# A change to a kernel

A Trainium2 kernel in raw Bass. Each change is traced through the code before it is run; then its result is given, and at the end why.

## The kernel

This version passes the check below. Parts that the changes do not touch are left out, as marked.

~~~python
from contextlib import ExitStack
import concourse.bass as bass
from concourse import mybir
F32 = mybir.dt.float32
I32 = mybir.dt.int32
U32 = mybir.dt.uint32
ALU = mybir.AluOpType
ACT = mybir.ActivationFunctionType
AX_X = mybir.AxisListType.X
P = 128
CHUNK = 4
SLOTS = 2
PASS = CHUNK * SLOTS
MASKED = -1000000000.0
# ... lines 15 to 21 stand in the diff
    GROUPS = B // P
    H0, H1 = a_w0.shape[1], a_w1.shape[1]
    M0, M1 = m_w0.shape[1], m_w1.shape[1]
    T //= 2
    PASSES = T // PASS
    COLS = CHUNK * P
    ONE0 = 96
    ONE1 = 64
    W = E + 1
    assert user_table.shape[0] == N and artist_table.shape[0] == N
    assert 2 * E == P and T % PASS == 0 and H0 <= ONE0 and H1 < ONE1 and M1 == ONE1
    with ExitStack() as ctx:
        def sb(name, shape, dt=F32):
            return ctx.enter_context(nc.sbuf_tensor(name, shape, dt))
        def ps(name, shape):
            return ctx.enter_context(nc.psum_tensor(name, shape, F32))
        def sem(name):
# ... lines 39 to 68 stand in the diff
        w_q = sb("w_q", [E + 1, H0])
        w_diff_lo = sb("w_diff_lo", [E, H0])
        w_1 = sb("w_1", [ONE0 + 1, H1])
        w_2 = sb("w_2", [ONE1 + 1, 1])
        slopes = sb("slopes", [P, 4])
        coslopes = sb("coslopes", [P, 4])
        mw_0 = sb("mw_0", [P, 2, M0])
        mb_0 = sb("mb_0", [M0, 1])
        mw_1 = sb("mw_1", [M0, M1])
        mb_1 = sb("mb_1", [M1, 1])
        mw_2 = sb("mw_2", [M1 + 1, 1])
        head_idx = sb("head_idx", [P, META], I32)
        head = sb("head", [P, 3, E])
        q_cur = sb("q_cur", [P, E])
        q_t = sb("q_t", [E + 1, P])
        left = sb("left", [P, 1])
        inv_sum = sb("inv_sum", [P, 1])
        feat = sb("feat", [P, GROUPS, 4 * E])
        stage = [sb(f"stage{k}", [P, 2 * CHUNK], I32) for k in range(SLOTS)]
        got = [sb(f"got{k}", [P, 2, CHUNK, E]) for k in range(SLOTS)]
        keys = [sb(f"keys{k}", [P, CHUNK + 1, P + 1]) for k in range(SLOTS)]
        keys_t = [sb(f"keys_t{k}", [P, COLS]) for k in range(SLOTS)]
        neg_0 = [sb(f"neg_0{k}", [H0, COLS]) for k in range(SLOTS)]
        hid_0 = [sb(f"hid_0{k}", [ONE0 + 1, COLS]) for k in range(SLOTS)]
        neg_1 = [sb(f"neg_1{k}", [H1, COLS]) for k in range(SLOTS)]
        hid_1 = [sb(f"hid_1{k}", [ONE1 + 1, COLS]) for k in range(SLOTS)]
        place = [sb(f"place{k}", [P, CHUNK]) for k in range(SLOTS)]
        open_ = [sb(f"open{k}", [P, CHUNK]) for k in range(SLOTS)]
        score = [sb(f"score{k}", [P, CHUNK + 1]) for k in range(SLOTS)]
# ... lines 98 to 124 stand in the diff
        s_zeroed = sem("s_zeroed")
        s_weights = sem("s_weights")
        s_wprep = sem("s_wprep")
# ... lines 128 to 135 stand in the diff
        s_state = sem("s_state")
        s_left = sem("s_left")
        s_inv = sem("s_inv")
        s_group = sem("s_group")
        s_stage = sems("s_stage")
        s_got = sems("s_got")
        s_summed = sems("s_summed")
# ... lines 143 to 150 left out
        s_hid1 = sems("s_hid1")
        s_l2 = sems("s_l2")
        s_open = sems("s_open")
        s_masked = sems("s_masked")
        s_max = sems("s_max")
        s_below = sems("s_below")
# ... lines 157 to 204 stand in the diff
                          allow_small_or_imprecise_dtypes=True).then_inc(s_const, 1)
            pool.memset(ident[:, :], 0.0).then_inc(s_const, 1)
# ... lines 207 to 224 stand in the diff
                    in_=row_sb[:, j, :], in_offset=None).then_inc(s_scattered, 16)
            head_loads, turn, loads = (pool.alloc_register(name) for name in ("head_loads", "turn", "loads"))
            for register in (head_loads, turn, loads):
                pool.reg_mov(register, 0)
            pool.wait_ge(s_planned, 1)
            with pool.Fori(0, GROUPS) as g:
                first, end = passes(pool, g)
                pool.reg_add(head_loads, head_loads, 16)
                pool.wait_ge(s_planned, 1)
                pool.wait_ge(s_head_idx, head_loads)
                for n, (table, col) in enumerate(((user_table, 1), (tag_table, 2), (artist_table, 3))):
                    pool.indirect_dma_start(
                        out=head[:, n, :], out_offset=None, in_=table,
                        in_offset=bass.IndirectOffsetOnAxis(ap=head_idx[:, col:col + 1].bitcast(U32), axis=0)) \
                        .then_inc(s_head, 16)
                with pool.Fori(first, end) as i:
                    pool.reg_add(turn, turn, 1)
                    pool.reg_add(loads, loads, 16)
                    for k in range(SLOTS):
                        pool.wait_ge(s_planned, 1)
                        pool.wait_ge(s_stage[k], loads)
                        pool.wait_ge(s_summed[k], turn)
                        for n, table in enumerate((tag_table, artist_table)):
                            for t in range(CHUNK):
                                c = n * CHUNK + t
                                pool.indirect_dma_start(
                                    out=got[k][:, n, t, :], out_offset=None, in_=table,
# ... lines 252 to 259 stand in the diff
            pool.wait_ge(s_out, 16 * GROUPS)
        @block.scalar
        def _(act):
            act.wait_ge(s_zeroed, 1)
            loads = [
                (w_keys[0:E, :], a_w0[3 * E:4 * E, :]), (w_keys[E:P, :], a_w0[E:2 * E, :]),
                (w_diff_hi[E:P, :], a_w0[2 * E:3 * E, :]), (w_diff_lo[:, :], a_w0[2 * E:3 * E, :]),
                (w_q[0:E, :], a_w0[0:E, :]), (w_q[E:E + 1, :], a_b0),
                (w_1[0:H0, :], a_w1), (w_1[ONE0:ONE0 + 1, :], a_b1),
                (w_2[0:H1, :], a_w2), (w_2[ONE1:ONE1 + 1, :], a_b2),
                (mw_0[:, :, :], m_w0.rearrange("(h k) n -> k h n", h=2)), (mw_1[:, :], m_w1),
                (mw_2[0:M1, :], m_w2), (mw_2[M1:M1 + 1, :], m_b2),
                (mb_0[:, :], m_b0), (mb_1[:, :], m_b1),
            ]
            for dst, src in loads:
# ... lines 275 to 280 stand in the diff
            def relu0(k, i):
                act.wait_ge(s_l0[k], i + 1)
                act.activation(neg_0[k][:, :], p_0[k][0:H0, :], ACT.Relu, scale=-1.0).then_inc(s_neg0[k], 1)
            def relu1(k, i):
                act.wait_ge(s_l1[k], i + 1)
                act.activation(neg_1[k][:, :], p_1[k][0:H1, :], ACT.Relu, scale=-1.0).then_inc(s_neg1[k], 1)
            def exp(k, i):
                act.wait_ge(s_below[k], i + 1)
                act.activation(prob[k][:, :], below[k][:, :], ACT.Exp).then_inc(s_prob[k], 1)
            def step(k, i, before):
                if before:
                    relu1(*before)
                turn(k, i)
# ... lines 294 to 326 stand in the diff
            def turn(k, i):
                pe.wait_ge(s_keys[k], i + 1)
                for t in range(CHUNK):
                    mm = pe.transpose(p_t[k][:, t * P:(t + 1) * P], keys[k][:, t, 0:P], ident[:, :])
                mm.then_inc(s_turned[k], 1)
            def layer0(k, i):
                pe.matmul(p_0[k][0:H0, :], w_q[:, :], q_t[:, :].unsqueeze(1).broadcast_to([E + 1, CHUNK, P]),
                          start=True, stop=False)
                pe.wait_ge(s_keys_t[k], i + 1)
                pe.matmul(p_0[k][0:H0, :], w_keys[:, :], keys_t[k][:, :],
                          start=False, stop=True).then_inc(s_l0[k], 1)
            def layer1(k, i):
                pe.wait_ge(s_hid0[k], i + 1)
                pe.matmul(p_1[k][0:H1, :], w_1[:, :], hid_0[k][:, :], start=True, stop=True).then_inc(s_l1[k], 1)
            def layer2(k, i):
                pe.wait_ge(s_hid1[k], i + 1)
                for t in range(CHUNK):
                    c = k * CHUNK + t
                    mm = pe.matmul(p_s[:, c:c + 1], hid_1[k][:, t * P:(t + 1) * P], w_2[:, :],
                                   start=True, stop=True)
                mm.then_inc(s_l2[k], 1)
            def step(k, i, before):
                turn(k, i)
                if before:
# ... lines 351 to 393 stand in the diff
                ins = dve.memset(tile[:, :], 0.0)
# ... lines 395 to 449 stand in the diff
                rows_ = keys[k][:, 0:CHUNK, :]
                dve.wait_ge(s_got[k], (i + 1) * (16 * 2 * CHUNK))
                dve.tensor_tensor(rows_[:, :, E:P], got[k][:, 0, :, :], got[k][:, 1, :, :], ALU.add) \
                    .then_inc(s_summed[k], 1)
                dve.wait_ge(s_summed[k], i + 2)
                dve.tensor_tensor(rows_[:, :, 0:E], rows_[:, :, E:P],
                                  q_cur[:, :].unsqueeze(1).broadcast_to([P, CHUNK, E]), ALU.mult) \
                    .then_inc(s_keys[k], 1)
            def prelu(hid, neg, x, coslope, done):
                dve.scalar_tensor_tensor(hid, neg, coslope, x, ALU.mult, ALU.add).then_inc(done, 1)
            def prelu0(k, i):
                dve.wait_ge(s_neg0[k], i + 1)
                prelu(hid_0[k][0:H0, :], neg_0[k][:, :], p_0[k][0:H0, :], coslopes[0:H0, 0:1], s_hid0[k])
            def prelu1(k, i):
                dve.wait_ge(s_neg1[k], i + 1)
                prelu(hid_1[k][0:H1, :], neg_1[k][:, :], p_1[k][0:H1, :], coslopes[0:H1, 1:2], s_hid1[k])
            def scores(k, i):
                o = 1 - k
                dve.tensor_scalar(open_[k][:, :], place[k][:, :], left[:, 0:1], HUGE, ALU.is_lt, ALU.mult) \
                    .then_inc(s_open[k], 1)
                dve.wait_ge(s_l2[k], i + 1)
                dve.wait_ge(s_open[k], i + 1)
                dve.scalar_tensor_tensor(score[k][:, 0:CHUNK], open_[k][:, :], MASKED,
                                         p_s[:, k * CHUNK:(k + 1) * CHUNK], ALU.add, ALU.min) \
                    .then_inc(s_masked[k], 1)
                if k == SLOTS - 1:
                    dve.tensor_scalar(left[:, :], left[:, :], -float(PASS), None, ALU.add).then_inc(s_left, 1)
                dve.wait_ge(s_masked[k], i + 1)
                dve.tensor_reduce(score[o][:, CHUNK:CHUNK + 1], score[k][:, :], AX_X, ALU.max) \
                    .then_inc(s_max[k], 1)
                dve.wait_ge(s_max[k], i + 1)
                dve.tensor_scalar(below[k][:, :], score[k][:, :], score[o][:, CHUNK:CHUNK + 1], None,
                                  ALU.subtract).then_inc(s_below[k], 1)
            def weigh(k, i):
                o = 1 - k
                dve.wait_ge(s_prob[k], i + 1)
                dve.wait_ge(s_sum[o], i + 1)
                if k == SLOTS - 1:
                    dve.wait_ge(s_left, i + 1)
                dve.tensor_tensor(part[k][:, :, :], keys[k][:, :, E:P + 1],
                                  prob[k][:, :].unsqueeze(2).broadcast_to([P, CHUNK + 1, W]), ALU.mult) \
                    .then_inc(s_part[k], 1)
                dve.wait_ge(s_part[k], i + 1)
                dve.tensor_reduce(keys[o][:, CHUNK, E:P + 1], part[k][:, :, :].rearrange("p t e -> p e t"),
                                  AX_X, ALU.add).then_inc(s_sum[k], 1)
            def step(k, i, before):
                fill(k, i)
                if before:
                    prelu1(*before)
                    scores(*before)
# ... lines 500 to 549 stand in the diff
    from concourse.bass_utils import run_bass_kernel_spmd as run
    x = {name: np.asarray(a) for name, a in inputs.items()}
    tags, artists = x["r_hist_tags"], x["r_hist_artists"]
    B, T = tags.shape
    hist = np.stack([tags.reshape(B, T // CHUNK, CHUNK), artists.reshape(B, T // CHUNK, CHUNK)], axis=2)
    own = np.stack([x["r_seq_lengths"], x["r_user_id"], x["r_target_tag"], x["r_target_artist"],
                    np.arange(B, dtype=np.int32)] + [np.zeros(B, np.int32)] * (META - 5), axis=1)
    arrays = {
        "lengths": x["r_seq_lengths"],
        "rows": np.concatenate([hist.reshape(B, 2 * T), own], axis=1),
        "user_table": x["L0_rec_user_table"], "tag_table": x["L0_rec_tag_table"],
        "artist_table": x["L0_rec_artist_table"],
    }
    for net in ("att", "mlp"):
        for n in range(3):
            arrays[f"{net}_w{n}"] = x[f"L0_rec_{net}_w{n}"].T
            arrays[f"{net}_b{n}"] = x[f"L0_rec_{net}_b{n}"]
            arrays[f"{net}_b{n}"] = arrays[f"{net}_b{n}"][:, None] if net == "mlp" and n < 2 \
                else arrays[f"{net}_b{n}"][None, :]
            if n < 2:
                arrays[f"{net}_a{n}"] = x[f"L0_rec_{net}_a{n}"]
    nc = bacc.Bacc("TRN2", target_bir_lowering=False, num_devices=1)
# ... lines 572 to 579 stand in the diff
~~~

## The check

Each version is built for the chip and then run in the instruction-level simulator with its race detector on. The run must end, and the outputs must be finite and agree with the reference within bounds. A version can fail by a data race, a semaphore race, a deadlock, NaN or inf, wrong values, a read of memory that it has not written, or a refusal by the build. The simulator fills memory that was never written with NaN and refuses most reads of bytes that still belong to an earlier tile. The race detector takes semaphore waits and drains, with what follows from them, as order. Queue order serves between TensorE's matmuls and transposes, except in the row-tile case below; on another engine it does not order a compute instruction's write after an earlier compute instruction's read, whatever the distance. It also counts as data races, when nothing orders them, two engines on one PSUM bank and 32-partition quadrant, reads included; two matmuls from different row tiles of one tiling mode into one bank and quadrant; and two Pool instructions in which different Q7 cores both read or both write the same 16 partitions, the cores being counted from each operand's start partition. A wait on an engine's compute instruction covers its earlier compute instructions. Most reads of SBUF or PSUM bytes last written under another tensor's name are refused, padding included.

## Change 1, to the kernel above

~~~diff
--- before.py
+++ after.py
@@ -15,7 +15,7 @@
 HUGE = 3.0e38
 META = 8
 def program(nc, lengths, rows, user_table, tag_table, artist_table, a_w0, a_b0, a_a0, a_w1, a_b1, a_a1,
-            a_w2, a_b2, m_w0, m_b0, m_a0, m_w1, m_b1, m_a1, m_w2, m_b2, sorted_rows, out):
+            a_w2, a_b2, m_w0, m_b0, m_a0, m_w1, m_b1, m_a1, m_w2, m_b2, keys_dram, sorted_rows, out):
     B, ROW = rows.shape
     T = ROW - META
     N, E = tag_table.shape
@@ -39,30 +39,33 @@
             return ctx.enter_context(nc.semaphore(name))
         def sems(name):
             return [sem(f"{name}{k}") for k in range(SLOTS)]
-        len_row = sb("len_row", [P, B], I32)
         len_own = sb("len_own", [P, GROUPS], I32)
-        tie_row = sb("tie_row", [P, B])
         tie_own = sb("tie_own", [P, GROUPS])
+        full_own = sb("full_own", [P, GROUPS])
+        walk_own = sb("walk_own", [P, GROUPS])
+        key_own = sb("key_own", [P, GROUPS])
+        neg_key = sb("neg_key", [P, GROUPS])
         key_row = sb("key_row", [P, B])
-        key_own = sb("key_own", [P, GROUPS])
-        full_row = sb("full_row", [P, B])
-        full_own = sb("full_own", [P, GROUPS])
         beats = sb("beats", [P, B])
+        signs = sb("signs", [P, B])
+        sign_sum = sb("sign_sum", [P, GROUPS])
         rank_f = sb("rank_f", [P, GROUPS])
         rank = sb("rank", [P, GROUPS], U32)
         row_sb = sb("row_sb", [P, GROUPS, ROW], I32)
-        wrap = sb("wrap", [P, ROW], I32)
-        lead = sb("lead", [1, GROUPS], I32)
-        lead_f = sb("lead_f", [1, GROUPS])
-        lead_full = sb("lead_full", [1, GROUPS])
-        pass_start = sb("pass_start", [1, PASSES])
+        wrap = sb("wrap", [P, GROUPS, ROW], I32)
+        perm = sb("perm", [P, GROUPS], I32)
+        pass_start = sb("pass_start", [P, PASSES])
+        walks = sb("walks", [P, PASSES, GROUPS])
+        walk_sum = sb("walk_sum", [P, PASSES])
+        ones = sb("ones", [P, 1])
+        group_start = sb("group_start", [1, GROUPS])
+        users_in = sb("users_in", [1, PASSES])
         pass_used = sb("pass_used", [1, GROUPS, PASSES])
         n_pass = sb("n_pass", [1, GROUPS])
         zeros16 = sb("zeros16", [1, GROUPS])
         spare = sb("spare", [1, 8])
         pass_end = sb("pass_end", [1, GROUPS])
         first_pass = sb("first_pass", [1, GROUPS + 1], I32)
-        perm = sb("perm", [P, GROUPS], I32)
         ident = sb("ident", [P, P])
         w_keys = sb("w_keys", [P, H0])
         w_diff_hi = sb("w_diff_hi", [P, H0])
@@ -98,27 +101,35 @@
         below = [sb(f"below{k}", [P, CHUNK + 1]) for k in range(SLOTS)]
         prob = [sb(f"prob{k}", [P, CHUNK + 1]) for k in range(SLOTS)]
         part = [sb(f"part{k}", [P, CHUNK + 1, W]) for k in range(SLOTS)]
-        feat_t = sb("feat_t", [P, 2, COLS])
-        mx_0 = sb("mx_0", [M0, COLS])
-        mneg_0 = sb("mneg_0", [M0, COLS])
-        mhid_0 = sb("mhid_0", [M0, COLS])
-        mx_1 = sb("mx_1", [M1, COLS])
-        mneg_1 = sb("mneg_1", [M1, COLS])
-        mhid_1 = sb("mhid_1", [M1 + 1, COLS])
+        feat_t = [sb(f"feat_t{k}", [P, 2, COLS]) for k in range(2)]
+        mx_0 = [sb(f"mx_0{k}", [M0, COLS]) for k in range(2)]
+        mneg_0 = [sb(f"mneg_0{k}", [M0, COLS]) for k in range(2)]
+        mhid_0 = [sb(f"mhid_0{k}", [M0, COLS]) for k in range(2)]
+        mx_1 = [sb(f"mx_1{k}", [M1, COLS]) for k in range(2)]
+        mneg_1 = [sb(f"mneg_1{k}", [M1, COLS]) for k in range(2)]
+        mhid_1 = [sb(f"mhid_1{k}", [M1 + 1, COLS]) for k in range(2)]
         result = sb("result", [P, GROUPS])
         p_t = [ps(f"p_t{k}", [P, COLS]) for k in range(SLOTS)]
         p_0 = [ps(f"p_0{k}", [P, COLS]) for k in range(SLOTS)]
         p_1 = [ps(f"p_1{k}", [P, COLS]) for k in range(SLOTS)]
         p_s = ps("p_s", [P, COLS])
         p_q = ps("p_q", [P, COLS])
+        p_m = [p_s, p_q, *p_t]
         s_len = sem("s_len")
         s_rows = sem("s_rows")
         s_const = sem("s_const")
         s_key = sem("s_key")
+        s_own_keys = sem("s_own_keys")
+        s_key_out = sem("s_key_out")
+        s_key_row = sem("s_key_row")
+        s_walk_sum = sem("s_walk_sum")
+        s_users_in = sem("s_users_in")
+        s_beats = sem("s_beats")
+        s_signs = sem("s_signs")
         s_rank = sem("s_rank")
-        s_clamp = sem("s_clamp")
+        s_wrap = sem("s_wrap")
+        s_clamped = sem("s_clamped")
         s_scattered = sem("s_scattered")
-        s_lead = sem("s_lead")
         s_plan = sem("s_plan")
         s_planned = sem("s_planned")
         s_perm = sem("s_perm")
@@ -128,8 +139,8 @@
         s_ones = sem("s_ones")
         s_head_idx = sem("s_head_idx")
         s_head = sem("s_head")
+        s_taken = sem("s_taken")
         s_head_used = sem("s_head_used")
-        s_head_sent = sem("s_head_sent")
         s_q_cur = sem("s_q_cur")
         s_q_turned = sem("s_q_turned")
         s_q_t = sem("s_q_t")
@@ -157,48 +168,81 @@
         s_prob = sems("s_prob")
         s_part = sems("s_part")
         s_sum = sems("s_sum")
-        s_mlp_pe = sem("s_mlp_pe")
-        s_mlp_act = sem("s_mlp_act")
-        s_mlp_dve = sem("s_mlp_dve")
+        s_feat_t = sem("s_feat_t")
+        s_feat_sb = sem("s_feat_sb")
+        s_m0 = sem("s_m0")
+        s_mx0 = sem("s_mx0")
+        s_mneg0 = sem("s_mneg0")
+        s_mhid0 = sem("s_mhid0")
+        s_m1 = sem("s_m1")
+        s_mx1 = sem("s_mx1")
+        s_mneg1 = sem("s_mneg1")
+        s_mhid1 = sem("s_mhid1")
+        s_m2 = sem("s_m2")
         s_result = sem("s_result")
         s_out = sem("s_out")
-        NW = 17
+        BATCHES = B // COLS
+        assert BATCHES == len(p_m)
+        HALF = GROUPS // 2
+        CLAMPS = [(0, GROUPS, 2 * T + 1, 2 * T + 4), (0, HALF, 0, 2 * T), (HALF, GROUPS, 0, 2 * T)]
         block = ctx.enter_context(nc.Block())
         def passes(eng, g):
             a = eng.value_load(first_pass[0:1, bass.ds(g, 1)], min_val=0, max_val=GROUPS * PASSES)
             b = eng.value_load(first_pass[0:1, bass.ds(g + 1, 1)], min_val=0, max_val=GROUPS * PASSES)
             return a, b
+        def first_end(eng):
+            return eng.value_load(first_pass[0:1, 1:2], min_val=2, max_val=PASSES)
         @block.sync
         def _(sp):
-            sp.dma_start(len_row[:, :], lengths.partition_broadcast(P)).then_inc(s_len, 16)
             sp.dma_start(len_own[:, :], lengths.rearrange("(p j) -> p j", p=P)).then_inc(s_len, 16)
             sp.dma_start(row_sb[:, :, :], rows.rearrange("(p j) c -> p j c", p=P)).then_inc(s_rows, 16)
+            sp.wait_ge(s_own_keys, 1)
+            sp.dma_start(keys_dram.rearrange("(p j) -> p j", p=P), key_own[:, :]).then_inc(s_key_out, 16)
+            sp.wait_ge(s_key_out, 16)
+            sp.dma_start(key_row[:, :], keys_dram.partition_broadcast(P)).then_inc(s_key_row, 16)
             sp.wait_ge(s_scattered, 16 * GROUPS)
-            by_group = sorted_rows.rearrange("(g p) c -> p g c", p=P)
-            with nc.allow_non_contiguous_dma(reason="one word per group"):
-                sp.dma_start(lead[:, :], by_group[0:1, :, 2 * T]).then_inc(s_lead, 16)
-                sp.dma_start(perm[:, :], by_group[:, :, 2 * T + 4]).then_inc(s_perm, 16)
             sp.wait_ge(s_planned, 1)
-            with sp.Fori(0, GROUPS) as g:
-                first, end = passes(sp, g)
-                sp.wait_ge(s_head_used, g + 1)
+            heads, landed = (sp.alloc_register(name) for name in ("heads", "landed"))
+            sp.reg_mov(heads, 0)
+            sp.reg_mov(landed, 0)
+            def load_head(g, again):
+                sp.reg_add(heads, heads, 1)
+                sp.wait_ge(s_planned, 1)
+                sp.wait_ge(s_head_used, heads)
+                if again:
+                    sp.wait_ge(s_got[0], landed)
                 sp.dma_start(head_idx[:, :], sorted_rows[bass.ds(g * P, P), 2 * T:2 * T + META]) \
                     .then_inc(s_head_idx, 16)
-                with sp.Fori(first, end) as i:
-                    at = nc.s_assert_within((i - first) * (2 * PASS), 0, (PASSES - 1) * (2 * PASS))
-                    for k in range(SLOTS):
-                        sp.wait_ge(s_summed[k], i + 1)
-                        sp.dma_start(stage[k][:, :],
-                                     sorted_rows[bass.ds(g * P, P),
-                                                 bass.ds(at + 2 * CHUNK * k, 2 * CHUNK)]) \
-                            .then_inc(s_stage[k], 16)
+            def load_stage(g, col, waits):
+                for k in range(SLOTS):
+                    if k in waits:
+                        sp.wait_ge(s_planned, 1)
+                        sp.wait_ge(s_got[k], landed)
+                    sp.dma_start(stage[k][:, :],
+                                 sorted_rows[bass.ds(g * P, P), bass.ds(col + 2 * CHUNK * k, 2 * CHUNK)]) \
+                        .then_inc(s_stage[k], 16)
+                sp.reg_add(landed, landed, 16 * 2 * CHUNK)
+            def group(g, first, end):
+                again = not isinstance(first, int)
+                load_head(g, again)
+                load_stage(g, 0, range(1, SLOTS) if again else ())
+                with sp.Fori(first + 1, end) as i:
+                    load_stage(g, nc.s_assert_within((i - first) * (2 * PASS), 2 * PASS, (PASSES - 1) * (2 * PASS),
+                               skip_runtime_bounds_check_because="a group has at most PASSES passes"),
+                               range(SLOTS))
+            group(0, 0, first_end(sp))
+            with nc.allow_non_contiguous_dma(reason="one word per user, once"):
+                sp.dma_start(perm[:, :], sorted_rows.rearrange("(g p) c -> p g c", p=P)[:, :, 2 * T + 4]) \
+                    .then_inc(s_perm, 16)
+            with sp.Fori(1, GROUPS) as g:
+                group(g, *passes(sp, g))
         @block.gpsimd
         def _(pool):
-            pool.iota(tie_row[:, :], [[-1, B]], base=B - 1, channel_multiplier=0,
-                      allow_small_or_imprecise_dtypes=True).then_inc(s_const, 1)
             pool.iota(tie_own[:, :], [[-1, GROUPS]], base=B - 1, channel_multiplier=-GROUPS,
                       allow_small_or_imprecise_dtypes=True).then_inc(s_const, 1)
             pool.iota(pass_start[:, :], [[PASS, PASSES]], base=0, channel_multiplier=0,
+                      allow_small_or_imprecise_dtypes=True).then_inc(s_const, 1)
+            pool.iota(group_start[:, :], [[P, GROUPS]], base=0, channel_multiplier=0,
                       allow_small_or_imprecise_dtypes=True).then_inc(s_const, 1)
             for k in range(SLOTS):
                 pool.iota(place[k][:, :], [[1, CHUNK]], base=CHUNK * k, channel_multiplier=0,
@@ -207,18 +251,8 @@
             pool.wait_ge(s_const, 6)
             pool.affine_select(out=ident[:, :], in_=ident[:, :], compare_op=ALU.not_equal, fill=1.0,
                                base=0, pattern=[[-1, P]], channel_multiplier=1).then_inc(s_const, 1)
-            pool.wait_ge(s_rows, 16)
-            for j in range(GROUPS):
-                for n, (lo, hi) in enumerate(((0, 2 * T), (2 * T + 1, 2 * T + 4))):
-                    x, y = row_sb[:, j, lo:hi], wrap[:, lo:hi]
-                    at = 3 * (2 * j + n)
-                    pool.tensor_scalar(y, x, 0.0, float(N), ALU.is_lt, ALU.mult).then_inc(s_clamp, 1)
-                    pool.wait_ge(s_clamp, at + 1)
-                    pool.tensor_tensor(x, x, y, ALU.add).then_inc(s_clamp, 1)
-                    pool.wait_ge(s_clamp, at + 2)
-                    pool.tensor_scalar(x, x, 0.0, float(N - 1), ALU.max, ALU.min).then_inc(s_clamp, 1)
-            pool.wait_ge(s_clamp, 6 * GROUPS)
             pool.wait_ge(s_rank, 1)
+            pool.wait_ge(s_clamped, 3)
             for j in range(GROUPS):
                 pool.indirect_dma_start(
                     out=sorted_rows, out_offset=bass.IndirectOffsetOnAxis(ap=rank[:, j:j + 1], axis=0),
@@ -252,8 +286,9 @@
                                     in_offset=bass.IndirectOffsetOnAxis(
                                         ap=stage[k][:, c:c + 1].bitcast(U32), axis=0)).then_inc(s_got[k], 16)
             pool.wait_ge(s_perm, 16)
-            pool.wait_ge(s_result, 1)
             for g in range(GROUPS):
+                if g % CHUNK == 0:
+                    pool.wait_ge(s_result, g // CHUNK + 1)
                 pool.indirect_dma_start(
                     out=out, out_offset=bass.IndirectOffsetOnAxis(ap=perm[:, g:g + 1].bitcast(U32), axis=0),
                     in_=result[:, g:g + 1], in_offset=None).then_inc(s_out, 16)
@@ -275,6 +310,16 @@
                 act.dma_start(dst, src).then_inc(s_weights, 16)
             for n, a in enumerate((a_a0, a_a1, m_a0, m_a1)):
                 act.dma_start(slopes[:, n:n + 1], a.partition_broadcast(P)).then_inc(s_weights, 16)
+            act.wait_ge(s_key_row, 16)
+            act.wait_ge(s_own_keys, 2)
+            for j in range(HALF, GROUPS):
+                if j > HALF:
+                    act.wait_ge(s_signs, j - HALF)
+                act.activation(signs[:, :], key_row[:, :], ACT.Sign, bias=neg_key[:, j:j + 1],
+                               accum_out=sign_sum[:, j:j + 1]).then_inc(s_signs, 1)
+            for n, (j0, j1, lo, hi) in enumerate(CLAMPS):
+                act.wait_ge(s_wrap, 2 * n + 2)
+                act.activation(row_sb[:, j0:j1, lo:hi], row_sb[:, j0:j1, lo:hi], ACT.Relu).then_inc(s_clamped, 1)
             def turn(k, i):
                 act.wait_ge(s_turned[k], i + 1)
                 act.activation(keys_t[k][:, :], p_t[k][:, :], ACT.Copy).then_inc(s_keys_t[k], 1)
@@ -294,33 +339,48 @@
                 if before:
                     exp(*before)
                 relu0(k, i)
-            act.wait_ge(s_planned, 1)
-            with act.Fori(0, GROUPS) as g:
-                first, end = passes(act, g)
+            def group(g, first, end, before):
+                if before:
+                    relu1(*before)
                 act.wait_ge(s_q_turned, g + 1)
                 act.activation(q_t[0:E, :], p_q[0:E, 0:P], ACT.Copy).then_inc(s_q_t, 1)
-                step(0, first, None)
+                turn(0, first)
+                if before:
+                    exp(*before)
+                relu0(0, first)
                 step(1, first, (0, first))
                 with act.Fori(first + 1, end) as i:
                     step(0, i, (1, i - 1))
                     step(1, i, (0, i))
-                relu1(1, end - 1)
-                exp(1, end - 1)
-            n_pe = n_dve = 0
-            for b in range(B // COLS):
+            act.wait_ge(s_planned, 1)
+            group(0, 0, first_end(act), None)
+            with act.Fori(1, GROUPS) as g:
+                first, end = passes(act, g)
+                group(g, first, end, (1, first - 1))
+            end = act.value_load(first_pass[0:1, GROUPS:GROUPS + 1], min_val=2, max_val=GROUPS * PASSES)
+            relu1(1, end - 1)
+            exp(1, end - 1)
+            def features(b):
                 for h in range(2):
-                    n_pe += 1
-                    act.wait_ge(s_mlp_pe, n_pe)
-                    act.activation(feat_t[:, h, :], p_t[h][:, :], ACT.Copy).then_inc(s_mlp_act, 1)
-                for neg, x in ((mneg_0, mx_0), (mneg_1, mx_1)):
-                    act.wait_ge(s_mlp_dve, n_dve + 1)
-                    act.activation(neg[:, :], x[:, :], ACT.Relu, scale=-1.0).then_inc(s_mlp_act, 1)
-                    n_dve += 2
-                n_pe += 3
-            act.wait_ge(s_mlp_pe, n_pe)
-            act.activation(result[:, :], p_s[:, 0:GROUPS], ACT.Sigmoid).then_inc(s_result, 1)
+                    act.wait_ge(s_feat_t, 2 * b + h + 1)
+                    act.activation(feat_t[b % 2][:, h, :], p_t[h][:, :], ACT.Copy).then_inc(s_feat_sb, 1)
+            for b in range(BATCHES):
+                if b == 0:
+                    features(b)
+                act.wait_ge(s_mx0, b + 1)
+                act.activation(mneg_0[b % 2][:, :], mx_0[b % 2][:, :], ACT.Relu, scale=-1.0).then_inc(s_mneg0, 1)
+                if b + 1 < BATCHES:
+                    features(b + 1)
+                act.wait_ge(s_mx1, b + 1)
+                act.activation(mneg_1[b % 2][:, :], mx_1[b % 2][:, :], ACT.Relu, scale=-1.0).then_inc(s_mneg1, 1)
+            for b in range(BATCHES):
+                act.wait_ge(s_m2, b + 1)
+                act.activation(result[:, b * CHUNK:(b + 1) * CHUNK], p_m[b][:, 0:CHUNK], ACT.Sigmoid) \
+                    .then_inc(s_result, 1)
         @block.tensor
         def _(pe):
+            pe.wait_ge(s_walk_sum, 1)
+            pe.matmul(p_q[0:1, 0:PASSES], ones[:, :], walk_sum[:, :], start=True, stop=True).then_inc(s_users_in, 1)
             pe.wait_ge(s_const, 7)
             pe.wait_ge(s_wprep, 2)
             pe.wait_ge(s_ones, 1)
@@ -351,43 +411,55 @@
                     layer2(*before)
                 layer0(k, i)
                 layer1(k, i)
-            pe.wait_ge(s_planned, 1)
-            with pe.Fori(0, GROUPS) as g:
-                first, end = passes(pe, g)
+            def group(g, first, end, before):
                 pe.wait_ge(s_planned, 1)
                 pe.wait_ge(s_q_cur, g + 1)
                 pe.transpose(p_q[0:E, 0:P], q_cur[:, :], ident[:, :]).then_inc(s_q_turned, 1)
+                turn(0, first)
+                if before:
+                    layer2(*before)
                 pe.wait_ge(s_q_t, g + 1)
-                step(0, first, None)
+                layer0(0, first)
+                layer1(0, first)
                 step(1, first, (0, first))
                 with pe.Fori(first + 1, end) as i:
                     step(0, i, (1, i - 1))
                     step(1, i, (0, i))
-                layer2(1, end - 1)
-            pe.wait_ge(s_group, GROUPS + 1)
-            n_act = n_dve = 0
-            for b in range(B // COLS):
+            pe.wait_ge(s_planned, 1)
+            group(0, 0, first_end(pe), None)
+            with pe.Fori(1, GROUPS) as g:
+                first, end = passes(pe, g)
+                group(g, first, end, (1, first - 1))
+            end = pe.value_load(first_pass[0:1, GROUPS:GROUPS + 1], min_val=2, max_val=GROUPS * PASSES)
+            layer2(1, end - 1)
+            def features(b):
+                if b:
+                    pe.wait_ge(s_feat_sb, 2 * b)
                 for h in range(2):
                     for g in range(CHUNK):
                         mm = pe.transpose(p_t[h][:, g * P:(g + 1) * P],
                                           feat[:, b * CHUNK + g, h * P:(h + 1) * P], ident[:, :])
-                    mm.then_inc(s_mlp_pe, 1)
-                n_act += 2
-                pe.wait_ge(s_mlp_act, n_act)
+                    mm.then_inc(s_feat_t, 1)
+            pe.wait_ge(s_group, GROUPS)
+            features(0)
+            for b in range(BATCHES):
+                pe.wait_ge(s_feat_sb, 2 * b + 2)
                 for h in range(2):
-                    mm = pe.matmul(p_0[0][0:M0, :], mw_0[:, h, :], feat_t[:, h, :], start=h == 0, stop=h == 1)
-                mm.then_inc(s_mlp_pe, 1)
-                n_dve += 2
-                pe.wait_ge(s_mlp_dve, n_dve)
-                pe.matmul(p_1[0][0:M1, :], mw_1[:, :], mhid_0[:, :], start=True, stop=True).then_inc(s_mlp_pe, 1)
-                n_dve += 2
-                pe.wait_ge(s_mlp_dve, n_dve)
-                n_act += 2
+                    mm = pe.matmul(p_0[b % 2][0:M0, :], mw_0[:, h, :], feat_t[b % 2][:, h, :],
+                                   start=h == 0, stop=h == 1)
+                mm.then_inc(s_m0, 1)
+                if b + 1 < BATCHES:
+                    if b + 2 == BATCHES:
+                        pe.wait_ge(s_group, GROUPS + 1)
+                    features(b + 1)
+                pe.wait_ge(s_mhid0, b + 1)
+                pe.matmul(p_1[b % 2][0:M1, :], mw_1[:, :], mhid_0[b % 2][:, :], start=True, stop=True) \
+                    .then_inc(s_m1, 1)
+                pe.wait_ge(s_mhid1, b + 1)
                 for g in range(CHUNK):
-                    c = b * CHUNK + g
-                    mm = pe.matmul(p_s[:, c:c + 1], mhid_1[:, g * P:(g + 1) * P], mw_2[:, :],
+                    mm = pe.matmul(p_m[b][:, g:g + 1], mhid_1[b % 2][:, g * P:(g + 1) * P], mw_2[:, :],
                                    start=True, stop=True)
-                mm.then_inc(s_mlp_pe, 1)
+                mm.then_inc(s_m2, 1)
         @block.vector
         def _(dve):
             for tile in (w_1, w_2, hid_0[0], hid_0[1], hid_1[0], hid_1[1]):
@@ -395,55 +467,66 @@
             ins.then_inc(s_zeroed, 1)
             dve.wait_ge(s_zeroed, 1)
             for tile, row in ((hid_0[0], ONE0), (hid_0[1], ONE0), (hid_1[0], ONE1), (hid_1[1], ONE1),
-                              (q_t, E), (mhid_1, M1)):
+                              (q_t, E), (mhid_1[0], M1), (mhid_1[1], M1)):
                 dve.memset(tile[row:row + 1, :], 1.0)
             for k in range(SLOTS):
                 dve.memset(keys[k][:, :, P:P + 1], 1.0)
+            dve.memset(ones[:, :], 1.0)
             dve.memset(zeros16[:, :], 0.0).then_inc(s_ones, 1)
-            dve.wait_ge(s_len, 32)
-            dve.wait_ge(s_const, 5)
-            n = 0
-            for ln, full, tie, key in ((len_row, full_row, tie_row, key_row), (len_own, full_own, tie_own, key_own)):
-                dve.tensor_scalar(full[:, :], ln[:, :], 0.0, float(T), ALU.is_le, ALU.mult).then_inc(s_key, 1)
-                dve.tensor_scalar(key[:, :], ln[:, :], 0.0, float(T), ALU.max, ALU.min).then_inc(s_key, 1)
-                n += 2
-                dve.wait_ge(s_key, n)
-                dve.tensor_tensor(full[:, :], full[:, :], key[:, :], ALU.add).then_inc(s_key, 1)
-                n += 1
-                dve.wait_ge(s_key, n)
-                dve.scalar_tensor_tensor(key[:, :], full[:, :], float(B), tie[:, :], ALU.mult, ALU.add) \
-                    .then_inc(s_key, 1)
-                n += 1
-            dve.wait_ge(s_key, n)
-            for j in range(GROUPS):
+            dve.wait_ge(s_len, 16)
+            dve.wait_ge(s_const, 3)
+            dve.tensor_scalar(full_own[:, :], len_own[:, :], 0.0, float(T), ALU.is_le, ALU.mult).then_inc(s_key, 1)
+            dve.tensor_scalar(walk_own[:, :], len_own[:, :], 0.0, float(T), ALU.max, ALU.min).then_inc(s_key, 1)
+            dve.wait_ge(s_key, 2)
+            dve.tensor_tensor(walk_own[:, :], full_own[:, :], walk_own[:, :], ALU.add).then_inc(s_key, 1)
+            dve.wait_ge(s_key, 3)
+            dve.scalar_tensor_tensor(key_own[:, :], walk_own[:, :], float(B), tie_own[:, :], ALU.mult, ALU.add) \
+                .then_inc(s_own_keys, 1)
+            dve.wait_ge(s_own_keys, 1)
+            dve.tensor_scalar(neg_key[:, :], key_own[:, :], -1.0, None, ALU.mult).then_inc(s_own_keys, 1)
+            dve.tensor_tensor(walks[:, :, :], walk_own[:, :].unsqueeze(1).broadcast_to([P, PASSES, GROUPS]),
+                              pass_start[:, :].unsqueeze(2).broadcast_to([P, PASSES, GROUPS]), ALU.is_gt) \
+                .then_inc(s_plan, 1)
+            dve.wait_ge(s_plan, 1)
+            dve.wait_ge(s_ones, 1)
+            dve.tensor_reduce(walk_sum[:, :], walks[:, :, :], AX_X, ALU.add).then_inc(s_walk_sum, 1)
+            dve.wait_ge(s_users_in, 1)
+            dve.tensor_copy(users_in[:, :], p_q[0:1, 0:PASSES]).then_inc(s_plan, 1)
+            dve.wait_ge(s_plan, 2)
+            dve.tensor_tensor(pass_used[:, :, :], users_in[:, :].unsqueeze(1).broadcast_to([1, GROUPS, PASSES]),
+                              group_start[:, :].unsqueeze(2).broadcast_to([1, GROUPS, PASSES]), ALU.is_gt) \
+                .then_inc(s_plan, 1)
+            dve.wait_ge(s_plan, 3)
+            dve.tensor_reduce(n_pass[:, :], pass_used[:, :, :], AX_X, ALU.add).then_inc(s_plan, 1)
+            dve.wait_ge(s_plan, 4)
+            dve.tensor_scalar(n_pass[:, :], n_pass[:, :], 2.0, None, ALU.max).then_inc(s_plan, 1)
+            dve.memset(first_pass[:, 0:1], 0).then_inc(s_plan, 1)
+            dve.wait_ge(s_plan, 6)
+            dve.tensor_tensor_scan(pass_end[:, :], n_pass[:, :], zeros16[:, :], 0.0, ALU.add, ALU.add) \
+                .then_inc(s_plan, 1)
+            dve.wait_ge(s_plan, 7)
+            dve.tensor_copy(first_pass[:, 1:GROUPS + 1], pass_end[:, :]).then_inc(s_planned, 1)
+            dve.wait_ge(s_key_row, 16)
+            for j in range(HALF):
+                if j:
+                    dve.wait_ge(s_beats, j)
                 dve.tensor_scalar(beats[:, :], key_row[:, :], key_own[:, j:j + 1], 0.0, ALU.is_gt, ALU.add,
-                                  accum_out=rank_f[:, j:j + 1]).then_inc(s_key, 1)
-                n += 1
-                dve.wait_ge(s_key, n)
+                                  accum_out=rank_f[:, j:j + 1]).then_inc(s_beats, 1)
+            dve.wait_ge(s_rows, 16)
+            for n, (j0, j1, lo, hi) in enumerate(CLAMPS):
+                x, y = row_sb[:, j0:j1, lo:hi], wrap[:, j0:j1, lo:hi]
+                dve.tensor_scalar(y, x, 0.0, float(N), ALU.is_lt, ALU.mult).then_inc(s_wrap, 1)
+                dve.wait_ge(s_wrap, 2 * n + 1)
+                dve.scalar_tensor_tensor(x, x, float(N - 1), y, ALU.min, ALU.add).then_inc(s_wrap, 1)
+            dve.wait_ge(s_signs, GROUPS - HALF)
+            dve.tensor_scalar(rank_f[:, HALF:GROUPS], sign_sum[:, HALF:GROUPS], float(B - 1), 0.5,
+                              ALU.add, ALU.mult).then_inc(s_beats, 1)
+            dve.wait_ge(s_beats, HALF + 1)
             dve.tensor_copy(rank[:, :], rank_f[:, :]).then_inc(s_rank, 1)
             dve.wait_ge(s_weights, 16 * 20)
             dve.tensor_tensor(w_keys[E:P, :], w_keys[E:P, :], w_diff_hi[E:P, :], ALU.subtract).then_inc(s_wprep, 1)
             dve.tensor_tensor(w_q[0:E, :], w_q[0:E, :], w_diff_lo[:, :], ALU.add).then_inc(s_wprep, 1)
             dve.tensor_scalar(coslopes[:, :], slopes[:, :], -1.0, 1.0, ALU.mult, ALU.add).then_inc(s_wprep, 1)
-            dve.wait_ge(s_lead, 16)
-            dve.tensor_scalar(lead_full[:, :], lead[:, :], 0.0, float(T), ALU.is_le, ALU.mult).then_inc(s_plan, 1)
-            dve.tensor_scalar(lead_f[:, :], lead[:, :], 0.0, float(T), ALU.max, ALU.min).then_inc(s_plan, 1)
-            dve.wait_ge(s_plan, 2)
-            dve.tensor_tensor(lead_f[:, :], lead_f[:, :], lead_full[:, :], ALU.add).then_inc(s_plan, 1)
-            dve.wait_ge(s_plan, 3)
-            dve.tensor_tensor(pass_used[:, :, :], lead_f[:, :].unsqueeze(2).broadcast_to([1, GROUPS, PASSES]),
-                              pass_start[:, :].unsqueeze(1).broadcast_to([1, GROUPS, PASSES]), ALU.is_gt) \
-                .then_inc(s_plan, 1)
-            dve.wait_ge(s_plan, 4)
-            dve.tensor_reduce(n_pass[:, :], pass_used[:, :, :], AX_X, ALU.add).then_inc(s_plan, 1)
-            dve.wait_ge(s_plan, 5)
-            dve.tensor_scalar(n_pass[:, :], n_pass[:, :], 2.0, None, ALU.max).then_inc(s_plan, 1)
-            dve.memset(first_pass[:, 0:1], 0).then_inc(s_plan, 1)
-            dve.wait_ge(s_plan, 7)
-            dve.tensor_tensor_scan(pass_end[:, :], n_pass[:, :], zeros16[:, :], 0.0, ALU.add, ALU.add) \
-                .then_inc(s_plan, 1)
-            dve.wait_ge(s_plan, 8)
-            dve.tensor_copy(first_pass[:, 1:GROUPS + 1], pass_end[:, :]).then_inc(s_planned, 1)
             for n, ahead in enumerate((s_head_used, s_group, s_sum[1], *s_summed)):
                 dve.memset(spare[:, n:n + 1], 0.0).then_inc(ahead, 1)
             def fill(k, i):
@@ -500,50 +583,59 @@
                 prelu0(k, i)
                 if before:
                     weigh(*before)
-            dve.wait_ge(s_planned, 1)
-            with dve.Fori(0, GROUPS) as g:
-                first, end = passes(dve, g)
-                dve.wait_ge(s_head_idx, (g + 1) * 16)
-                dve.wait_ge(s_head, (g + 1) * (16 * 3))
-                dve.tensor_copy(q_cur[:, :], head[:, 1, :]).then_inc(s_q_cur, 1)
-                dve.tensor_copy(left[:, :], head_idx[:, 0:1]).then_inc(s_state, 1)
-                dve.memset(score[0][:, CHUNK:CHUNK + 1], -HUGE).then_inc(s_state, 1)
-                dve.wait_ge(s_group, g + 1)
-                dve.memset(keys[0][:, CHUNK, E:P + 1], 0.0).then_inc(s_state, 1)
-                dve.tensor_copy(feat[:, bass.ds(g, 1), 0:3 * E].rearrange("p a b -> p (a b)"),
-                                head[:, :, :].rearrange("p a b -> p (a b)")).then_inc(s_head_used, 1)
-                dve.wait_ge(s_q_cur, g + 1)
-                dve.wait_ge(s_state, (g + 1) * 3)
-                step(0, first, None)
-                step(1, first, (0, first))
-                with dve.Fori(first + 1, end) as i:
-                    step(0, i, (1, i - 1))
-                    step(1, i, (0, i))
-                prelu1(1, end - 1)
-                scores(1, end - 1)
-                weigh(1, end - 1)
+            def finish(g, end):
                 dve.wait_ge(s_sum[1], end + 1)
                 dve.reciprocal(inv_sum[:, :], keys[0][:, CHUNK, P:P + 1]).then_inc(s_inv, 1)
                 dve.wait_ge(s_inv, g + 1)
                 dve.tensor_scalar(feat[:, bass.ds(g, 1), 3 * E:4 * E].rearrange("p a b -> p (a b)"),
                                   keys[0][:, CHUNK, E:P], inv_sum[:, 0:1], None, ALU.mult).then_inc(s_group, 1)
-            n_pe = n_act = n_dve = 0
-            for b in range(B // COLS):
-                n_pe += 2
-                n_act += 2
-                for x, xs, neg, hid, bias, cos in (
-                        (p_0[0][0:M0, :], mx_0, mneg_0, mhid_0, mb_0, coslopes[0:M0, 2:3]),
-                        (p_1[0][0:M1, :], mx_1, mneg_1, mhid_1, mb_1, coslopes[0:M1, 3:4])):
-                    n_pe += 1
-                    n_act += 1
-                    dve.wait_ge(s_mlp_pe, n_pe)
-                    dve.tensor_scalar(xs[:, :], x, bias[:, 0:1], None, ALU.add).then_inc(s_mlp_dve, 1)
-                    n_dve += 1
-                    dve.wait_ge(s_mlp_dve, n_dve)
-                    dve.wait_ge(s_mlp_act, n_act)
-                    prelu(hid[0:xs.shape[0], :], neg[:, :], xs[:, :], cos, s_mlp_dve)
-                    n_dve += 1
-                n_pe += 1
+            def group(g, first, end, before):
+                dve.wait_ge(s_head, (g + 1) * (16 * 3))
+                dve.tensor_copy(q_cur[:, :], head[:, 1, :]).then_inc(s_q_cur, 1)
+                dve.tensor_copy(feat[:, bass.ds(g, 1), 0:3 * E].rearrange("p a b -> p (a b)"),
+                                head[:, :, :].rearrange("p a b -> p (a b)")).then_inc(s_taken, 1)
+                dve.wait_ge(s_q_cur, g + 1)
+                fill(0, first)
+                if before:
+                    prelu1(*before)
+                    scores(*before)
+                prelu0(0, first)
+                if before:
+                    weigh(*before)
+                    finish(g - 1, first)
+                dve.wait_ge(s_group, g + 1)
+                dve.wait_ge(s_taken, g + 1)
+                dve.memset(score[0][:, CHUNK:CHUNK + 1], -HUGE).then_inc(s_state, 1)
+                dve.memset(keys[0][:, CHUNK, E:P + 1], 0.0).then_inc(s_state, 1)
+                dve.wait_ge(s_head_idx, (g + 1) * 16)
+                dve.tensor_copy(left[:, :], head_idx[:, 0:1]).then_inc(s_head_used, 1)
+                dve.wait_ge(s_state, (g + 1) * 2)
+                dve.wait_ge(s_head_used, g + 2)
+                step(1, first, (0, first))
+                with dve.Fori(first + 1, end) as i:
+                    step(0, i, (1, i - 1))
+                    step(1, i, (0, i))
+            dve.wait_ge(s_planned, 1)
+            group(0, 0, first_end(dve), None)
+            with dve.Fori(1, GROUPS) as g:
+                first, end = passes(dve, g)
+                group(g, first, end, (1, first - 1))
+            end = dve.value_load(first_pass[0:1, GROUPS:GROUPS + 1], min_val=2, max_val=GROUPS * PASSES)
+            prelu1(1, end - 1)
+            scores(1, end - 1)
+            weigh(1, end - 1)
+            finish(GROUPS - 1, end)
+            for b in range(BATCHES):
+                for x, xs, neg, hid, bias, cos, s_x, s_xs, s_neg, s_hid in (
+                        (p_0, mx_0, mneg_0, mhid_0, mb_0, coslopes[0:M0, 2:3], s_m0, s_mx0, s_mneg0, s_mhid0),
+                        (p_1, mx_1, mneg_1, mhid_1, mb_1, coslopes[0:M1, 3:4], s_m1, s_mx1, s_mneg1, s_mhid1)):
+                    m = xs[0].shape[0]
+                    dve.wait_ge(s_x, b + 1)
+                    dve.tensor_scalar(xs[b % 2][:, :], x[b % 2][0:m, :], bias[:, 0:1], None, ALU.add) \
+                        .then_inc(s_xs, 1)
+                    dve.wait_ge(s_xs, b + 1)
+                    dve.wait_ge(s_neg, b + 1)
+                    prelu(hid[b % 2][0:m, :], neg[b % 2][:, :], xs[b % 2][:, :], cos, s_hid)
 def kernel(**inputs):
     import numpy as np
     import concourse.bacc as bacc
@@ -572,8 +664,10 @@
     arrays = {name: np.ascontiguousarray(a) for name, a in arrays.items()}
     t = {name: nc.dram_tensor(name, a.shape, mybir.dt.from_np(a.dtype), kind="ExternalInput").ap()
          for name, a in arrays.items()}
+    keys_dram = nc.dram_tensor("keys_dram", (B,), F32, kind="Internal").ap()
     sorted_rows = nc.dram_tensor("sorted_rows", arrays["rows"].shape, I32, kind="Internal").ap()
     out = nc.dram_tensor("out", (B, 1), F32, kind="ExternalOutput").ap()
     net = [t[f"{n}_{p}"] for n in ("att", "mlp") for p in ("w0", "b0", "a0", "w1", "b1", "a1", "w2", "b2")]
-    program(nc, t["lengths"], t["rows"], t["user_table"], t["tag_table"], t["artist_table"], *net, sorted_rows, out)
+    program(nc, t["lengths"], t["rows"], t["user_table"], t["tag_table"], t["artist_table"], *net,
+            keys_dram, sorted_rows, out)
     return run(nc, [arrays], core_ids=[0]).results[0]["out"].reshape(B)
~~~

### Trace

1. Hunks in order.
- Signature and tensors: `keys_dram` is added; `len_row`, `tie_row`, `full_row`, `lead*` go. `signs`, `sign_sum`, `walks`, `walk_sum`, `ones`, `users_in`, `group_start`, `neg_key` arrive; `wrap` grows to [P, GROUPS, ROW].
- MLP buffers are doubled; `p_m = [p_s, p_q, *p_t]` reuses four of the eight banks.
- Semaphores: `s_mlp_*` are split per stage; `s_taken`, `s_beats`, `s_signs`, `s_wrap`, `s_clamped` and others are new.
- SP: key round trip through DRAM, and stage loads that wait on `s_got` instead of `s_summed`.
- Pool: the clamps move to DVE and ACT. The output scatter goes in four parts.
- ACT, PE, DVE: half the ranks by Sign, a plan from counts, groups joined without a drain, a pipelined MLP.

2. Are the constants consistent? Pool increments `s_const` for `tie_own`, `pass_start`, `group_start`, two `place` iotas and the `ident` memset: 6, then `affine_select` gives 7. DVE's `wait_ge(s_const, 3)` covers exactly the three iotas that its keys and plan read. `assert BATCHES == len(p_m)` needs B = 2048, so GROUPS = 16 and HALF = 8, which agrees with the name `zeros16`.

3. The plan. `walk_own` is written after `s_key` 2 and read after `s_key` 3. `walks` raises `s_plan` to 1 and `walk_sum` follows. `ones` is set before `s_ones`, for which DVE waits before it raises `s_walk_sum`, so PE's first matmul reads written bytes. Its output is p_q[0:1, 0:PASSES] and `users_in` reads it after `s_users_in`. Then `s_plan` runs 2 (copy), 3 (pass_used), 4 (reduce), 5 (max), 6 (memset), 7 (scan), each wait matching. The number of users whose walk exceeds a pass start is greater than g*P exactly when the sorted leader of group g is still walking, so `n_pass` equals the old value. PE's next p_q write comes after `s_planned`, hence after DVE's read.

4. The ranks. SP writes `key_own` to `keys_dram` after `s_own_keys` 1, waits `s_key_out` 16, and only then broadcasts; the Trainium skill's DMA page says that the completion semaphore is what orders such a pair. Keys are distinct because of the tie term, so the sum of signs is greater minus less, and greater plus less is B-1: (sum + B-1) * 0.5 is the rank. `signs` and `beats` are each rewritten only after a wait on the previous instruction. DVE waits `s_signs` 8 and `s_beats` 9 before its reads.

5. The clamps. For x = -3: y = N, min leaves -3, the sum is N-3 and Relu keeps it. For x = N+5: min gives N-1, y = 0. For x below -N the sum is negative and Relu gives 0. These are the old results. `s_wrap` is 1, 2, then 3, 4, then 5, 6; ACT waits for 2, 4, 6. Does the scatter see loaded rows although `s_rows` is no longer waited for on Pool? `wait_ge(s_clamped, 3)` follows ACT, which follows DVE, which waited `s_rows`. ACT reaches the Relus only after its signs, and DVE needs those signs only after posting all `s_wrap`, so no cycle forms.

6. SP's stage loads, with passes 3 in group 0. Group 0 loads both slots unwaited, `landed` = 128. i=1 waits `s_got[k]` >= 128, the eight gathers of pass 0, so the indices are consumed. i=2 waits 256, then `landed` = 384. Group 1 waits `s_got[0]` 384 in `load_head` and `s_got[1]` 384 before slot 1. Could a later gather supply the count? Pool's next gathers need `s_stage[k]`, which that very load raises. Overwriting `got` is still guarded on Pool by `s_summed[k]`, `turn`.

7. The head. `heads` is 1 at group 0 and the spare memset has supplied 1. For group 1 it is 2, raised by `left` being copied, after DVE waited `s_taken`, `s_q_cur` and `s_head`. So `head` and `head_idx` have been read by DVE and by the gathers before SP reloads. The gathers and fills of the old group's last pass need no new head, so nothing waits in a ring.

8. The joined group on DVE, g = 1, first = 3. `q_cur` is rewritten while the old group's last `fill` had read it on the same queue: is that write ordered? `prelu0(1, 2)` waited `s_neg0[1]`, which follows layer0, the ACT turn, the PE turn and `s_keys[1]` 3, raised by that multiply. It is ordered. PE's old transpose is behind `s_q_t` on the same chain.

9. Running state at the join. `scores(1, 2)` uses old `left`, `weigh(1, 2)` waits `s_left` 3 and `s_prob[1]` 3, so `below`'s read of score[0]'s last column has finished before the -HUGE memset. `finish(0, 3)` waits `s_sum[1]` 4: one spare plus three. It raises `s_group` to 2, for which group 1 waits before clearing keys[0]'s sum row. The clears raise `s_state` to 4, waited; `left`'s copy raises `s_head_used` to 3, waited as g+2. The first consumers, `scores(0, 3)` and `weigh(0, 3)`, come in the following `step(1, …)`. For group 0 the same counts are 2 and 2.

10. PE and ACT at the join. PE turns slot 0, then `layer2(1, 2)` writes p_s. Might DVE still read p_s in `scores(0, 2)`? That precedes `fill(0, 3)` and `prelu1(1, 2)` with waits between, and PE waits `s_hid1[1]`. ACT's `relu1(1, 2)` needs `s_l1[1]` 3, already issued by PE; `q_t` is overwritten after `s_q_turned`, a PE instruction behind every old layer0. `layer0` waits for `s_q_t`. No circular wait appears.

11. MLP features. `features(0)` waits `s_group` 16, finishing groups 0 to 14; batches 0 to 2 read groups 0 to 11. `features(3)` comes at b = 2, where `b + 2 == BATCHES` adds the wait for 17. `s_feat_sb` 2, 4, 6 free p_t for the next batch. ACT rewrites feat_t[0] for batch 2 after `s_feat_t` 5, which PE raises behind matmul 0.

12. Bank reuse in `p_m`. At b = 2 the final matmul writes p_t[0], which also held `features(3)`. Has ACT finished reading it? PE waits `s_mhid1` 3, whose prelu waits `s_mneg1` 3, and ACT issues that after `features(3)`; a wait on a compute instruction covers earlier compute instructions of that engine. At b = 3 p_t[1] is equally covered. p_s at b = 0 follows `s_mhid1` 1, behind DVE's last `scores`. p_q's last ACT read is behind `s_q_t`.

13. Double buffers. mx_0[0] at b = 2 is written after `s_m0` 3; PE issued that after `s_mhid0` 1, so the DVE prelu of b = 0 is done. mneg and mhid close through `s_mx0`, `s_m0`, `s_m1` likewise. Row M1 of both `mhid_1` tiles is set to 1.0. `result` is written four columns at a time, and Pool waits `s_result` 1 to 4.

14. Legality and space. Operands of the new DVE instructions with two SBUF inputs start at partition 0. GpSimd touches no PSUM. The total cannot be formed, since T is not printed; `wrap` grows by 15 rows of ROW words, against three removed B-wide rows and one added, `signs`.

15. Weighing: no fault was found. The riskiest new access is the p_t[0] write by the last layer of batch 2, closed by `pe.wait_ge(s_mhid1, b + 1)` together with ACT's order. What remains open is space and builder checks of the new register expressions. The forecast is a pass.

Verdict before the run: it passes the check (chance of passing: 82 in 100).

### Result

The version passed the check.

## Why change 1 passed

A near version failed with a data race:

~~~text
PsumBankConflict: PSUM bank conflict (core 0): PE WRITE(p_q) and the earlier Activation READ(p_q) both use PSUM bank 7, partitions 0-31, and nothing orders them: the earlier instruction is Activation instruction #1809 and engine PE is only synchronized with Activation instructions through #1807.
Prior Instruction I-643 : ACT Activation wait:S[s_m2]>=2 out=[dt.float32@result_set+4:[[16, 128], [1, 4]]] in=[dt.float32@p_q_set:[[512, 128], [1, 4]], 0, 1, 0] func=ActivationFunctionType.Sigmoid  update:S[s_result]++1
[cut]
~~~

From that version to this one:

~~~diff
--- before.py
+++ after.py
@@ -115,5 +115,5 @@
         p_s = ps("p_s", [P, COLS])
         p_q = ps("p_q", [P, COLS])
-        p_m = [p_s, p_q]
+        p_m = [p_s, p_q, *p_t]
         s_len = sem("s_len")
         s_rows = sem("s_rows")
@@ -183,4 +183,5 @@
         s_out = sem("s_out")
         BATCHES = B // COLS
+        assert BATCHES == len(p_m)
         HALF = GROUPS // 2
         CLAMPS = [(0, GROUPS, 2 * T + 1, 2 * T + 4), (0, HALF, 0, 2 * T), (HALF, GROUPS, 0, 2 * T)]
@@ -375,5 +376,5 @@
             for b in range(BATCHES):
                 act.wait_ge(s_m2, b + 1)
-                act.activation(result[:, b * CHUNK:(b + 1) * CHUNK], p_m[b % 2][:, 0:CHUNK], ACT.Sigmoid) \
+                act.activation(result[:, b * CHUNK:(b + 1) * CHUNK], p_m[b][:, 0:CHUNK], ACT.Sigmoid) \
                     .then_inc(s_result, 1)
         @block.tensor
@@ -457,5 +458,5 @@
                 pe.wait_ge(s_mhid1, b + 1)
                 for g in range(CHUNK):
-                    mm = pe.matmul(p_m[b % 2][:, g:g + 1], mhid_1[b % 2][:, g * P:(g + 1) * P], mw_2[:, :],
+                    mm = pe.matmul(p_m[b][:, g:g + 1], mhid_1[b % 2][:, g * P:(g + 1) * P], mw_2[:, :],
                                    start=True, stop=True)
                 mm.then_inc(s_m2, 1)
~~~

The rule comes from the check and the message: two engines on one PSUM bank and quadrant need an order. The Trainium skill's PSUM page calls that collision a hardware error.

The easiest break is the last MLP layer. ACT issues all four Sigmoids after its whole batch loop, so no wait that PE makes on a later batch covers them. `p_m = [p_s, p_q, *p_t]` with `p_m[b]` gives each batch its own bank, so no final matmul returns to a bank that a Sigmoid reads.

The near version had `p_m[b % 2]`. At b = 3 PE rewrites p_q, while the Sigmoid of b = 1 (`wait:S[s_m2]>=2`) is #1809. PE's `s_mhid1` wait reaches, through `s_mneg1`, only ACT's last loop instruction, which likely is #1807, hence "only synchronized … through #1807". At b = 2 p_s was also rewritten, before the Sigmoid of b = 0 could be issued; that Sigmoid would then read batch 2's scores.

The added banks hold the features of batch 3 first. ACT's copies of p_t precede its `s_mneg1` increment of b = 2, and `pe.wait_ge(s_mhid1, b + 1)` at b = 2 follows that through DVE's prelu.

The trace in hindsight. The forecast was right. Step 12 decided it: it takes the four `p_m` banks one at a time and closes the p_t reuse by `s_mhid1` 3 and `s_mneg1` 3. It never says that the Sigmoids come after ACT's loop, nor that one bank per batch is what keeps them apart from later matmuls; that was the risk that the near version ran into. The counts recompute: `s_group` 16 covers groups 0 to 14 and 17 all of them; `s_beats` 9; `landed` 384 after three passes. Step 14's space doubt, open because T is not printed, and step 15's doubt over register expressions are settled for the build by the pass.

To carry over. When the reads of PSUM results are moved behind an engine's whole loop, check that no later trip writes the same bank, since waits on that loop's instructions do not cover reads issued after it.
